# A change to a kernel

A Trainium2 kernel in raw Bass. Each change is traced through the code before it is run; then its result is given, and at the end why.

## The inputs

From the reference program:

~~~python
kernel_name = 'mk_prb_d1_jaxref_r4_306c30'
_drawn_inputs = setup_inputs
def setup_inputs(seed: int=0):
    np.random.seed(seed)
    _w = jnp.asarray
    def _L0_attn_setup():
        import jax, jax.numpy as jnp
        import numpy as np
        import math
        NH, NKV, D = (32, 8, 128)
        def _alibi_slopes(n):
            cp2 = 2 ** math.floor(math.log2(n))
            base = 2.0 ** (-8.0 / cp2)
            slopes = base ** np.arange(1, cp2 + 1, dtype=np.float32)
            if cp2 != n:
                extra_base = 2.0 ** (-4.0 / cp2)
                extra = extra_base ** np.arange(1, 1 + 2 * (n - cp2), 2, dtype=np.float32)
                slopes = np.concatenate([slopes, extra])
            return slopes.astype(np.float32)
        key = jax.random.key(seed)
        k1, k2, k3 = jax.random.split(key, 3)
        B, S, H = (4, 256, 1024)
        qkv_out = NH * D + 2 * NKV * D
        return {'hidden_states': jax.random.normal(k1, (B, S, H), jnp.float32) * 0.02, 'w_qkv': jax.random.normal(k2, (H, qkv_out), jnp.float32) * 0.02, 'w_o': jax.random.normal(k3, (NH * D, H), jnp.float32) * 0.02}
    _L0_attn_in = _L0_attn_setup()
    def _L0_ffn_setup():
        import jax, jax.numpy as jnp
        import numpy as np
        RANKS = (8, 16, 32, 64)
        TOPK = 1
        SCALING = 1.0 / 4
        key = jax.random.key(seed)
        ks = jax.random.split(key, 7)
        D_IN, D_OUT, MAX_R, N_RANKS = (1024, 1024, 64, len(RANKS))
        B_, S_ = (4, 512)
        return {'hidden_states': jax.random.normal(ks[0], (B_, S_, D_IN), jnp.float32), 'W': jax.random.normal(ks[1], (D_OUT, D_IN), jnp.float32) * 0.02, 'b': jax.random.normal(ks[2], (D_OUT,), jnp.float32) * 0.02, 'A': jax.random.normal(ks[3], (MAX_R, D_IN), jnp.float32) * 0.02, 'B': jnp.zeros((D_OUT, MAX_R), jnp.float32) + jax.random.normal(ks[4], (D_OUT, MAX_R), jnp.float32) * 0.02, 'gate_w': jax.random.normal(ks[5], (N_RANKS, D_IN), jnp.float32) * 0.02, 'gate_b': jax.random.normal(ks[6], (N_RANKS,), jnp.float32) * 0.02}
    _L0_ffn_in = _L0_ffn_setup()
    _d = {'L0_attn_hidden_states': _L0_attn_in['hidden_states'], 'L0_attn_w_qkv': _L0_attn_in['w_qkv'], 'L0_attn_w_o': _L0_attn_in['w_o'], 'L0_ffn_W': _L0_ffn_in['W'], 'L0_ffn_b': _L0_ffn_in['b'], 'L0_ffn_A': _L0_ffn_in['A'], 'L0_ffn_B': _L0_ffn_in['B'], 'L0_ffn_gate_w': _L0_ffn_in['gate_w'], 'L0_ffn_gate_b': _L0_ffn_in['gate_b']}
    _x0 = _d['L0_attn_hidden_states']
    _d['L0_attn_hidden_states'] = jax.random.normal(jax.random.fold_in(jax.random.key(seed), 1), (4, 512, 1024), dtype=_x0.dtype)
    del _x0
    return _d
def setup_inputs(seed=0):
    import zlib
    import numpy as np
    out = dict(_drawn_inputs(seed))
    spreads = {}
    factors = {'L0_ffn_b': 3.562, 'L0_ffn_gate_b': 25.518}
    for name, (base, spread) in spreads.items():
        noise = np.random.default_rng([zlib.crc32(name.encode()), seed]).standard_normal(out[name].shape)
        drawn = base * np.exp(spread * noise) if base else spread * noise
        out[name] = jnp.asarray(drawn.astype(out[name].dtype))
    for name, factor in factors.items():
        out[name] = (out[name] * factor).astype(out[name].dtype)
    return out
~~~

## The kernel

This version passes the check below. Parts that the changes do not touch are left out, as marked.

~~~python
from contextlib import ExitStack
import numpy as np
import concourse.bass as bass
from concourse import mybir
ALU = mybir.AluOpType
ACT = mybir.ActivationFunctionType
AX = mybir.AxisListType
F32 = mybir.dt.float32
F32R = mybir.dt.float32r
P = 128
HIDDEN = 1024
HEADS = 32
KV_HEADS = 8
G = HEADS // KV_HEADS
D = 128
BATCH = 4
SEQ = 512
# ... lines 18 to 26 left out
PAIRS = BATCH // 2
TT = 8
KT = 4
QT = SEQ // P
NP = QT * (QT + 1) // 2 * P
OFF = [P * (i * (i + 1) // 2) for i in range(QT)]
TOFF = {0: 0, 1: 512, 3: 896, 2: 1024}
MATRICES = 7
VALUES, KEYS, FFN, Q0, Q1, Q2, Q3 = range(MATRICES)
QUERIES = {Q0: 0, Q1: 1, Q2: 2, Q3: 3}
STEPS = 7
STARTS = (0, 1, 3)
LAST = Q3
TOTAL = PAIRS * MATRICES * STEPS
UNITS = BATCH * HEADS
EARLY = 6
SETS = UNITS // G
PARTS = 2 * STEPS
SHARES = (range(0, 4), range(4, 7), range(7, 11), range(11, 14))
OUT_SUMS = ((0, 3), (0, 2), (0, 6), (0, 4), (1, 3), (1, 2), (1, 6), (1, 4))
# ... lines 47 to 61 stand in the diff
        base = 16512
        def at(name, offset, shape, dt=F32):
            return nc.alloc_sbuf_tensor_at(name, shape, dt, offset=base + offset)
        def sem(name):
            return ctx.enter_context(nc.semaphore(name))
        K = 1024
        x_hi = at("x_hi", 0, [P, STEPS, KT, SEQ], F32R)
        x_lo = at("x_lo", 56 * K, [P, STEPS, KT, SEQ], F32R)
        x_raw = at("x_raw", 56 * K, [P, STEPS, KT, SEQ])
        w_hi = at("w_hi", 112 * K, [P, 3, 1024], F32R)
        w_lo = at("w_lo", 124 * K, [P, 3, 1024], F32R)
        raw = [at(f"raw{i}", (136 + 8 * i) * K, [P, KT * 512]) for i in range(4)]
        res_a = at("res_a", 168 * K, [P, 4, 512])
        res_b = at("res_b", 176 * K, [P, 4, 512])
        res_hi = at("res_hi", 184 * K, [P, 4, 512], F32R)
        lora_hi = at("lora_hi", 184 * K, [P, HIDDEN], F32R)
        lora_lo = at("lora_lo", 188 * K, [P, HIDDEN], F32R)
        lora_raw = at("lora_raw", 176 * K, [P, HIDDEN])
        rows = at("rows", 16 * K, [P, TT, HIDDEN])
        ag_raw = at("ag_raw", 192 * K, [P, 8 * AG])
        ag_hi = at("ag_hi", 192 * K + 2176, [P, 8 * AG], F32R)
        ag_lo = at("ag_lo", 192 * K + 4352, [P, 8 * AG], F32R)
        ag_rows = at("ag_rows", 192 * K + 6528, [P, 1024])
        ag_out = at("ag_out", 192 * K + 10624, [P, TT, AG])
        u_mask = at("u_mask", 192 * K, [P, TT, R])
        u_hi = at("u_hi", 192 * K + 2176, [P, 1024], F32R)
# ... lines 88 to 93 stand in the diff
        moments = at("moments", rest + 640, [P, TT, 2])
        rstd = at("rstd", rest + 704, [P, TT])
        root = at("root", rest + 736, [P, TT])
# ... lines 97 to 104 left out
        row_inv = at("row_inv", rest + 1632, [P, QT])
        d_mask = at("d_mask", rest + 1664, [P, QT, R])
# ... lines 107 to 121 stand in the diff
        op_raw = [at(f"op_raw{i}", place_, [P, 2, P]) for i, place_ in enumerate(places)]
        op_raw[6] = at("op_last", rest + 1664, [P, 2, P])
        acc = at("acc", 180 * K, [P, ACC_PLACES, 2, HIDDEN])
        qk_s = nc.dram_tensor("qk_s", (BATCH, HEADS + KV_HEADS, P, 2, SEQ), F32).ap()
# ... lines 126 to 131 stand in the diff
        score_bank = {3: ps_c[:, :], 2: ps_b[:, 0:3 * P], 0: ps_a[:, 0:P], 1: ps_a[:, 2 * P:4 * P]}
        score_rest = ps_a[:, P:2 * P]
# ... lines 134 to 160 left out
        s_bank = sem("s_bank")
# ... lines 162 to 187 left out
        s_u_hi = sem("s_u_hi")
        s_u_lo = sem("s_u_lo")
# ... lines 190 to 199 stand in the diff
        s_neg_max = sem("s_neg_max")
        s_exp = sem("s_exp")
# ... lines 202 to 211 left out
        s_fill = sem("s_fill")
# ... lines 213 to 215 left out
        def number(pr, m, st):
            return (pr * MATRICES + m) * STEPS + st
# ... lines 218 to 250 left out
        def unit(n):
            return n // (2 * G) % PAIRS, n // GROUP_UNITS, n // G % 2, n % G
        def fills(n):
            s, c = (n - 2) // G - 1, (n - 2) % G
            if s < 0 or s >= SETS:
                return []
            return [(s, part // STEPS, part % STEPS) for part in SHARES[c]]
        def shaped(n):
            s, c = (n - 1) // G - 1, (n - 1) % G
            if not 0 <= s < SETS:
                return s, [], []
            return s, [OUT_SUMS[i] for i in SUM_SHARES[c]], list(SHARES[c])
        def at_blocks(s, tile):
            one, two = at_raw[s % 2]
            first, second = slice(tile * P, (tile + 1) * P), slice((tile + 2) * P, (tile + 3) * P)
            return one[:, :, first], two[:, :, first], one[:, :, second], two[:, :, second]
        def op_source(s, part):
            tile, k = part // STEPS, part % STEPS
            b11, b21, _, b22 = at_blocks(s, tile)
# ... lines 270 to 295 stand in the diff
            sp.dma_start(ident[:, :], consts[:, SEQ:SEQ + P]).then_inc(s_ident, 16)
            def tokens(pr, t):
                if pr:
                    sp.wait_ge(s_bank, 4 * (number(pr - 1, LAST, t + 2) + 1))
                for j in range(2):
                    sp.dma_start(rows[:, 2 * t + j, :],
                                 x[bass.ds((pr * 2 + j) * SEQ + t * P, P), :]).then_inc(s_rows[2 * t + j], 16)
            def weights(pr, m, i, st):
# ... lines 304 to 309 stand in the diff
            tokens(0, 2)
            tokens(0, 3)
            for i in range(1, 4):
                weights(0, 0, i, None)
            for pr in range(PAIRS):
# ... lines 315 to 360 stand in the diff
                (pr, _, b, _), tile = unit(p // 2 * G), p % 2
                if p >= ACC_PLACES:
# ... lines 363 to 366 left out
            def put_out(p):
                (pr, g, b, _), tile = unit(p // 2 * G), p % 2
                sp.wait_ge(s_acc, STEPS * (p + 1))
                for half in range(2):
                    to = out if g == GROUPS - 1 else acc_s
# ... lines 372 to 385 left out
            sp.wait_ge(s_bank, 4 * (number(PAIRS - 1, LAST, 2) + 1))
            for n in range(UNITS):
# ... lines 388 to 397 left out
                sp.dma_start(q[:, n % 2].bitcast(F32), qk_s[pr * 2 + b, g * G + h]).then_inc(s_q[n % 2], 16)
                if h == 0:
                    if n >= 2 * G:
                        sp.wait_ge(s_o, (n - G) // 2)
                    sp.dma_start(v[:, s % 2].bitcast(F32),
                                 v_s[pr * 2 + b, g].rearrange("p l t d -> p l (t d)")).then_inc(s_v[s % 2], 16)
                if n == 0:
                    sp.wait_ge(s_bank, 4 * (number(PAIRS - 1, LAST, 4) + 1))
                    sp.dma_start(dist[:, :], consts[:, 0:SEQ]).then_inc(s_dist, 16)
# ... lines 407 to 410 left out
            for i in range(ACC_PLACES):
                sp.wait_ge(s_out[i], 32 * len(range(i, 2 * SETS, ACC_PLACES)))
        @block.gpsimd
        def _(pool):
            pool.dma_start(gbias[:, :], gate_b.partition_broadcast(P)).then_inc(s_const, 16)
            pool.dma_start(slopes[:, :], consts[:, SEQ + P:SEQ + P + HEADS]).then_inc(s_const, 16)
            pool.dma_start(lora_raw[0:LK, :], w_lora).then_inc(s_lora_raw, 16)
            def differences(pr, t):
                i, mine = pr * QT + t, slice(t * P, (t + 1) * P)
# ... lines 420 to 423 left out
                nc.gpsimd.tensor_tensor(t3, b22, t3, ALU.subtract).then_inc(s_t, 1)
                nc.gpsimd.tensor_tensor(t2, b22, t1, ALU.subtract).then_inc(s_t, 1)
                if pr and t == 0:
                    pool.wait_ge(s_bank, 4 * number(pr, VALUES, 0))
                pool.wait_ge(s_x_raw, 3 * i + 3)
                pool.wait_ge(s_t, 3 * i + 2)
                nc.gpsimd.tensor_tensor(t4, b21, t2, ALU.subtract).then_inc(s_t, 1)
            differences(0, 0)
            def store(m, pr, i, j, level, source, signal):
# ... lines 433 to 438 left out
                first = (HEADS if m == KEYS else 8 * QUERIES[m]) + 4 * i
# ... lines 440 to 444 left out
            for pr in range(PAIRS):
                for m in range(MATRICES):
# ... lines 447 to 455 left out
                    if m == FFN:
# ... lines 457 to 465 left out
                        pool.wait_ge(s_drain_v, drained(number(pr, m, 1), 3)[1])
# ... lines 467 to 469 left out
                        pool.wait_ge(s_drain_v, drained(number(pr, m, 4), 3)[1])
                        pool.dma_start(block_of(acc_s, pr, 1, 1), res_a[:, :, :]).then_inc(s_store_a, 16)
                        pool.wait_ge(s_drain_v, drained(number(pr, m, 5), 3)[1])
# ... lines 473 to 475 left out
                        pool.wait_ge(s_drain_v, drained(number(pr, m, 6), 3)[1])
# ... lines 477 to 486 left out
                    pool.wait_ge(s_drain_v, drained(number(pr, m, 6), 3)[1])
                    store(m, pr, 1, 0, 1, res_b[:, :, :], s_store_b)
                    if m == LAST and pr + 1 < PAIRS:
                        differences(pr + 1, 0)
            def out_sum(s, tile, k):
                b11, b21, b12, b22 = at_blocks(s, tile)
                to = op_raw[k][:, :, :]
                first, second = {3: (b12, b11), 2: (b22, op_raw[3][:, :, :]), 4: (b22, b12),
                                 6: (b21, op_raw[2][:, :, :])}[k]
                if k == 6 and (s or tile):
                    pool.wait_ge(s_op_lo, op_used(s, tile * STEPS + k))
                elif s or tile:
                    pool.wait_ge(s_fill, op_used(s, tile * STEPS + k))
                if k in (2, 6):
                    pool.wait_ge(s_op_sum, len(OUT_SUMS) * s + OUT_SUMS.index((tile, {2: 3, 6: 2}[k])) + 1)
                nc.gpsimd.tensor_tensor(to, first, second, ALU.subtract).then_inc(s_op_sum, 1)
            def out_low(s, part):
                if s or part >= STEPS:
                    pool.wait_ge(s_fill, op_used(s, part))
# ... lines 506 to 531 stand in the diff
                    if s == 0:
                        pool.wait_ge(s_bias, G)
                    pool.wait_ge(s_at_raw, G // 2 * (s + 1))
                for tile, k in new_sums:
# ... lines 536 to 543 stand in the diff
                (st_hi, st_lo), (mv_hi, mv_lo) = st, mv
                pe.matmul(to, st_hi, mv_hi, start=start, stop=False, skip_group_check=True)
                pe.matmul(to, st_hi, mv_lo, start=False, stop=False, skip_group_check=True)
                return pe.matmul(to, st_lo, mv_hi, start=False, stop=stop, skip_group_check=True)
            def operand(n, kt, s):
                _, m, st = place(n)
                slot, at_ = (2 * n + kt // 2) % 3, 512 * (kt % 2)
                if m in (VALUES, FFN):
                    mine, whole = slice(s * P, (s + 1) * P), slice(at_, at_ + 512)
                    return ((x_hi[:, st, kt, mine], x_lo[:, st, kt, mine]),
                            (w_hi[:, slot, whole], w_lo[:, slot, whole]))
                mine = slice(at_ + s * P, at_ + (s + 1) * P)
                return ((w_hi[:, slot, mine], w_lo[:, slot, mine]),
                        (x_hi[:, st, kt, :], x_lo[:, st, kt, :]))
# ... lines 558 to 562 left out
            def lora(to, s, half, operands):
                mine, cols = slice(s * P, (s + 1) * P), slice(half * 512, (half + 1) * 512)
# ... lines 565 to 569 left out
            def step(pr, m, st):
# ... lines 571 to 575 left out
                for kt in range(KT):
                    if kt % 2 == 0:
                        weights_ready(n, kt // 2)
                        if m == VALUES and st >= 2:
                            pe.wait_ge(s_x_lo, 10 * pr + 2 * (st - 2) + kt // 2 + 1)
                    if kt == 2:
                        between(pr, m, st)
                    for s in range(4):
# ... lines 584 to 596 left out
                        if kt == KT - 1:
                            last.then_inc(s_bank, 1)
            def turn(pr, t):
                for c, bank in enumerate(turned(pr, t)):
# ... lines 601 to 603 left out
                    if t == 0 and pr:
                        pe.wait_ge(*drained(number(pr, VALUES, 0) - 2, c))
                    if t == 1 and pr:
                        pe.wait_ge(*drained(number(pr, VALUES, 0) - 1, c))
# ... lines 608 to 615 left out
            def first_tile(pr, t):
# ... lines 617 to 627 left out
                last.then_inc(s_bank, 1)
# ... lines 629 to 686 left out
            def scores(n):
# ... lines 688 to 691 left out
                for c, i in enumerate((3, 2, 0, 1)):
# ... lines 693 to 696 left out
                    cut, keys = slice(i * P, (i + 1) * P), slice(0, (i + 1) * P)
# ... lines 698 to 721 left out
            def attend(n):
                s, first = n // G, n - 1
                if first % G == 0:
                    pe.wait_ge(s_v[s % 2], 16 * (s // 2 + 1))
                pe.wait_ge(s_pt_lo, 3 * n + 3)
                if first >= 2:
                    pe.wait_ge(s_at_raw, first // 2)
                for half, js in enumerate(((0, 1), (0, 1, 3, 2))):
                    for j in js:
                        tile = slice(j * P, (j + 1) * P)
                        since, until = max(2 * half, j), 2 * half + 2
                        cols = slice(TOFF[j] + (since - j) * P, TOFF[j] + (until - j) * P)
                        to = o_banks[half][:, :].rearrange("p (u c) -> p u c", u=2)[:, :, (since - 2 * half) * P:2 * P]
                        last = product(to, (v[:, s % 2, 0, tile], v[:, s % 2, 1, tile]),
                                       (pt_hi[:, :, cols], pt_lo[:, :, cols]), j == 0, j == js[-1])
                last.then_inc(s_o, 1)
            def fill_in(s, tile, k):
# ... lines 739 to 752 stand in the diff
            for pr in range(PAIRS):
                first_step(pr)
                for m in range(MATRICES):
                    for st in range(1 if m == VALUES else 0, STEPS):
                        after_between(pr, m, st)
                        step(pr, m, st)
            for n in range(UNITS + G + 2):
# ... lines 760 to 764 left out
                if n == 1:
                    pe.wait_ge(*drained(TOTAL - 2, 3))
                    for s in range(4):
                        pe.wait_ge(*drained(TOTAL - 1, s))
# ... lines 769 to 777 left out
        def _(act):
            def high(to, source, signal):
                nc.scalar.activation(to, source, ACT.Copy).then_inc(signal, 1)
            def weights(n, half):
# ... lines 782 to 785 left out
                if before >= 0:
                    if before % 2:
                        act.wait_ge(s_bank, 4 * (before // 2 + 1))
# ... lines 789 to 806 left out
            def turned_tile(pr, t):
                i, mine = pr * QT + t, slice(t * P, (t + 1) * P)
# ... lines 809 to 814 left out
            def second_tile(pr, t):
                i, mine = pr * QT + t, slice(t * P, (t + 1) * P)
# ... lines 817 to 831 left out
            def leave(n):
# ... lines 833 to 835 left out
                if st in (0, 2, 3):
# ... lines 837 to 841 left out
                    for s in range(4):
                        act.wait_ge(s_bank, 4 * n + s + 1)
                        high(res[:, s, :], bank_of(n, s)[:, :], s_drain_a)
                    return
                i = {1: 0, 4: 1, 5: 2, 6: 3}[st]
                if st == 6:
                    act.wait_ge(s_store_h, stores_h(pr, m, 3))
                    act.wait_ge(s_res_lo, 3 * plain(pr, m) + 3)
                    for s in range(4):
                        act.wait_ge(s_bank, 4 * n + s + 1)
# ... lines 852 to 901 left out
            def outputs(n):
                s = n // G
                act.wait_ge(s_o, (n + 1) // 2)
                if s >= 2:
                    act.wait_ge(s_op_lo, PARTS * (s - 1))
# ... lines 907 to 909 left out
                for half, bank in enumerate(o_banks):
                    last = nc.scalar.activation(at_raw[s % 2][n % G // 2][:, :, half * 2 * P:(half + 1) * 2 * P],
# ... lines 912 to 919 left out
            def out_high(s, part):
                k = part % STEPS
                if s or part >= STEPS:
                    act.wait_ge(s_fill, op_used(s, part))
                if k in (0, 1, 5):
                    act.wait_ge(s_at_raw, G // 2 * (s + 1))
# ... lines 926 to 939 stand in the diff
            turned_tile(0, 0)
            normalised(0, 1)
# ... lines 942 to 945 left out
            for pr in range(PAIRS):
                operands(pr)
                for m in range(MATRICES):
                    for st in range(STEPS):
                        n = number(pr, m, st)
                        weights(n + 1, 0)
                        later_operand(pr, m, st, 0)
                        if m or st:
# ... lines 954 to 962 stand in the diff
                if 3 <= n < UNITS + 2 and n % 2:
                    outputs(n - 2)
# ... lines 965 to 970 left out
                        exponential(n, c)
                for part in new:
# ... lines 973 to 980 stand in the diff
            def link(ins):
                links[0] += 1
                ins.then_inc(s_link, 1)
                dve.wait_ge(s_link, links[0])
            def low(to, source, high, signal):
                nc.vector.tensor_tensor(to, source, high.bitcast(F32), ALU.subtract).then_inc(signal, 1)
            def weights(n, half):
                if n >= TOTAL:
                    return
                dve.wait_ge(s_w_hi, split(n, half))
                low(w_lo[:, (2 * n + half) % 3, :], raw[WEIGHT[place(n)[2]]][:, half * 1024:(half + 1) * 1024],
                    w_hi[:, (2 * n + half) % 3, :], s_w_lo)
            def deviation(pr, t):
# ... lines 994 to 1003 left out
                nc.vector.tensor_scalar(root[:, two], moments[:, two, 1], EPS, None, ALU.add).then_inc(s_var, 1)
# ... lines 1005 to 1015 left out
            def turned_tile(pr, t):
                i, mine = pr * QT + t, slice(t * P, (t + 1) * P)
                b11 = in_tiles(turned(pr, t)[0])
                dve.wait_ge(s_x_raw, 3 * i + 1)
                nc.vector.tensor_tensor(x_raw[:, 3, :, mine], x_raw[:, 4, :, mine], b11, ALU.subtract).then_inc(s_t1, 1)
                dve.wait_ge(s_x0_hi, i + 1)
                low(x_lo[:, 0, :, mine], b11, x_hi[:, 0, :, mine], s_x0_lo)
            def second_tile(pr, t):
                i, mine = pr * QT + t, slice(t * P, (t + 1) * P)
# ... lines 1025 to 1035 left out
            def later_operand(pr, m, st, half):
# ... lines 1037 to 1039 left out
                part = slice(2 * half, 2 * half + 2)
                low(x_lo[:, st + 1, part, :], x_raw[:, st + 1, part, :], x_hi[:, st + 1, part, :], s_x_lo)
            def weight_sums(pr, m, st):
                a11, a12, a21, a22 = (r[:, :] for r in raw)
                g = pr * MATRICES + m
                if st == 0:
                    dve.wait_ge(s_raw[2], 16 * (g + 1))
                    dve.wait_ge(s_raw[3], 16 * (2 * g + 1))
                    nc.vector.tensor_tensor(a22, a21, a22, ALU.add).then_inc(s_sum, 1)
                    dve.wait_ge(s_sum, sums(pr, m) + 1)
                    nc.vector.tensor_tensor(a21, a11, a21, ALU.subtract).then_inc(s_sum, 1)
                    dve.wait_ge(s_w_lo, split(number(pr, m, 0), 1))
                    dve.wait_ge(s_sum, sums(pr, m) + 2)
                    nc.vector.tensor_tensor(a11, a22, a11, ALU.subtract).then_inc(s_sum, 1)
                if st == 1:
                    dve.wait_ge(s_w_lo, split(number(pr, m, 1), 1))
                    dve.wait_ge(s_sum, sums(pr, m) + 3)
                    nc.vector.tensor_tensor(a12, a12, a11, ALU.subtract).then_inc(s_sum, 1)
            def add(res, n, s):
                dve.wait_ge(s_bank, 4 * n + s + 1)
                nc.vector.tensor_tensor(res[:, s, :], bank_of(n, s)[:, :], res[:, s, :], ALU.add).then_inc(s_drain_v, 1)
            def leave(n):
# ... lines 1062 to 1078 left out
                if st == 6:
                    dve.wait_ge(s_store_b, stores_r(pr, m, 1))
                    for s in range(4):
                        dve.wait_ge(s_last_hi, 4 * plain(pr, m) + s + 1)
                        low(res_b[:, s, :], bank_of(n, s)[:, :], res_hi[:, s, :], s_drain_v)
# ... lines 1084 to 1146 left out
            def gate_scores():
# ... lines 1148 to 1151 left out
                nc.vector.tensor_tensor(d, z, gate_col[:, 0].unsqueeze(2).to_broadcast([P, TT, E]),
                                        ALU.subtract).then_inc(s_gate, 1)
# ... lines 1154 to 1164 left out
            def gate_masks():
# ... lines 1166 to 1179 left out
                nc.vector.tensor_tensor(d_mask[:, :, :], u_mask[:, 0:QT, :], u_mask[:, QT:TT, :],
                                        ALU.subtract).then_inc(s_u, 1)
            def bias_of(h):
                nc.vector.tensor_scalar(bias[:, h, :], dist[:, :], slopes[:, h:h + 1], None, ALU.mult).then_inc(s_bias, 1)
            def next_bias(g, h):
                dve.wait_ge(s_bias, (g - 1) * G + h + 1)
                nc.vector.tensor_scalar(bias[:, h, :], bias[:, h, :], slopes[:, g * G + h:g * G + h + 1], None,
                                        ALU.mult).then_inc(s_bias, 1)
            def maxima(n):
                pr, g, b, h = unit(n)
                dve.wait_ge(s_bias, g * G + h + 1)
                if n >= 2:
                    dve.wait_ge(s_pt, 3 * (n - 1))
                for c, i in enumerate(SCORES):
# ... lines 1194 to 1196 left out
                    if i == 1:
                        first = probs[:, n % 2, 0:P]
                        nc.vector.tensor_tensor(first, score_rest, bias[:, h, SEQ - P:SEQ], ALU.add).then_inc(s_rest, 1)
# ... lines 1200 to 1202 left out
                    nc.vector.tensor_tensor_reduce(
                        out=to, in0=score_bank[i], in1=added, scale=-SCALE, scalar=3e38,
                        op0=ALU.add, op1=ALU.min, accum_out=neg_max[:, i:i + 1]).then_inc(s_neg_max, 1)
# ... lines 1206 to 1219 left out
            def transposed(n):
                for i, (ps, to, width) in enumerate(t_banks):
                    dve.wait_ge(s_pt_hi, 3 * n + i + 1)
                    low(pt_lo[:, n % 2, to:to + width], ps[:, 0:width], pt_hi[:, n % 2, to:to + width], s_pt_lo)
            def add_fill(s, tile, k):
                p = 2 * s + tile
                f = STEPS * p + k
                half, second = {0: (0, 0), 1: (0, 0), 2: (0, 1), 3: (1, 1), 4: (1, 1), 5: (0, 1), 6: (1, 0)}[k]
                dve.wait_ge(s_acc_in[p % ACC_PLACES], 32 * (p // ACC_PLACES + 1))
                dve.wait_ge(s_fill, f + 1)
                before = f - {1: 1, 4: 1, 5: 3}.get(k, 7)
                if before >= 0:
# ... lines 1232 to 1243 stand in the diff
            reciprocals(0, 1)
            turned_tile(0, 0)
# ... lines 1246 to 1249 left out
            for pr in range(PAIRS):
                operands(pr)
                for m in range(MATRICES):
                    for st in range(STEPS):
                        n = number(pr, m, st)
# ... lines 1255 to 1259 left out
                            weight_sums(pr, m, st)
                        if m or st:
# ... lines 1262 to 1272 stand in the diff
                if 1 <= n < UNITS:
                    maxima(n)
                for f in todo[:1]:
# ... lines 1276 to 1289 stand in the diff
    dist = np.where(rel >= 0, np.sqrt(np.maximum(rel, 0).astype(np.float32)), np.float32(MASKED))
    slopes = np.float32(2.0 ** (-8.0 / HEADS)) ** np.arange(1, HEADS + 1, dtype=np.float32)
    ratios = slopes.astype(np.float64)
    ratios[G:] = ratios[G:] / ratios[:-G]
    ratios[:G] /= -SCALE
# ... lines 1295 to 1298 left out
def kernel(L0_attn_hidden_states, L0_attn_w_qkv, L0_attn_w_o, L0_ffn_W, L0_ffn_b, L0_ffn_A, L0_ffn_B,
# ... lines 1300 to 1305 left out
    matrices = {VALUES: w_qkv[:, 5], KEYS: w_qkv[:, 4], FFN: np.asarray(L0_ffn_W).T,
                Q0: w_qkv[:, 0], Q1: w_qkv[:, 1], Q2: w_qkv[:, 2], Q3: w_qkv[:, 3]}
# ... lines 1308 to 1323 left out
~~~

## The check

Each version is built for the chip and then run in the instruction-level simulator with its race detector on. The run must end, and the outputs must be finite and agree with the reference within bounds. A version can fail by a data race, a semaphore race, a deadlock, NaN or inf, wrong values, a read of memory that it has not written, or a refusal by the build. The simulator fills memory that was never written with NaN and refuses most reads of bytes that still belong to an earlier tile.

## Change 1, to the kernel above

~~~diff
--- before.py
+++ after.py
@@ -47,15 +47,13 @@
 SUM_SHARES = (range(0, 3), range(3, 4), range(4, 7), range(7, 8))
 GROUPS = KV_HEADS
 GROUP_UNITS = SETS // GROUPS * G
-WO_SUMS = (4, 2, 5, 3)
-WO_SUMS_IN = {6: (4, 2), 7: (5,), 8: (3,)}
-WO_HIGHS = (1, 2, 0, 6, 3, 4, 5)
-HIGHS_IN = {6: (1,), 7: (2,), 8: (0, 6), 9: (3, 4), 10: (5,)}
-WO_LOWS = (1, 0, 6, 2, 3, 4, 5)
-LOWS_EARLY = {9: (2,), 10: (4,)}
-LOWS_LAST = {6: (1,), 8: (0, 6), 9: (3,), 10: (5,)}
-WO_PLACES = 9
-WO_TURNS = (2, 1, 3, 0, 4, 6, 5)
+QUARTERS = 4 * KV_HEADS
+JOBS = QUARTERS * STEPS
+WO_ORDER = (6, 1, 0, 4, 2, 5, 3)
+STEP_JOBS = (0, 5, 4, 7, 7, 4, 3)
+LAST_JOBS = (1, 5, 4, 7, 4, 2, 0)
+SLOTS = 4
+WO_PLACES = 11
 ACC_PLACES = 3
 def block_program(nc, x, w_all, w_o, w_ag, w_lora, gate_b, consts, out):
     with ExitStack() as ctx:
@@ -88,6 +86,8 @@
         u_lo = at("u_lo", 192 * K + 6528, [P, 1024], F32R)
         d_hi = at("d_hi", 192 * K, [P, 512], F32R)
         d_lo = at("d_lo", 192 * K + 10624, [P, 512], F32R)
+        wp_raw = [at(f"wp_raw{i}", (192 + i) * K, [P, 256]) for i in range(4)]
+        wp = at("wp", 196 * K, [P, SLOTS, 2, 256], F32R)
         rest = 192 * K + 12800
         ident = at("ident", rest, [P, P])
         stats = at("stats", rest + 512, [P, 2, 2, 6])
@@ -107,15 +107,13 @@
         q = at("q", 0, [P, 2, 2, SEQ], F32R)
         k = at("k", 8 * K, [P, 2, 2, SEQ], F32R)
         v = at("v", 16 * K, [P, 2, 2, SEQ], F32R)
-        wo_raw = [at(f"wo_raw{i}", (24, 28, 42, 46)[i] * K, [P, 1024]) for i in range(4)]
         at_raw = [[at(f"at_raw{i}{j}", ((50, 165), (169, 173))[i][j] * K, [P, 2, SEQ]) for j in range(2)] for i in range(2)]
         dist = at("dist", 32 * K, [P, SEQ])
-        bias = at("bias", 34 * K, [P, G, SEQ])
+        bias = at("bias", 24 * K, [P, G, SEQ])
         probs = at("probs", 56 * K, [P, 2, NP])
         pt_hi = at("pt_hi", 66 * K, [P, 2, NP], F32R)
         pt_lo = at("pt_lo", 76 * K, [P, 2, NP], F32R)
-        wo = at("wo", 86 * K, [P, WO_PLACES, 2, 1024], F32R)
-        wo_sum = at("wo_sum", 86 * K, [P, WO_PLACES, 2, 1024])
+        wo = [at(f"wo{i}", place_ * K, [P, 2, 1024], F32R) for i, place_ in enumerate((*range(86, 158, 8), 34, 42))]
         op_hi = at("op_hi", 158 * K, [P, STEPS, 2, P], F32R)
         places = [i * K for i in (177, 178, 179, 54, 55, 32, 33)]
         op_lo = [at(f"op_lo{i}", place_, [P, 2, P], F32R) for i, place_ in enumerate(places)]
@@ -126,6 +124,7 @@
         v_s = nc.dram_tensor("v_s", (BATCH, KV_HEADS, P, 2, QT, D), F32).ap()
         acc_s = nc.dram_tensor("acc_s", (TOKENS, HIDDEN), F32).ap()
         lora_s = nc.dram_tensor("lora_s", (2, LK, HIDDEN), F32).ap()
+        wo_s = nc.dram_tensor("wo_s", (KV_HEADS, STEPS, P, 2, 1024), F32).ap()
         banks = [ctx.enter_context(nc.psum_tensor(f"ps{i}", [P, 512], F32)) for i in range(8)]
         ps_c, ps_b, ps_a, ps_t0, ps_t1, ps_o = banks[0:6]
         fill = banks[6:8]
@@ -190,10 +189,12 @@
         s_q = [sem(f"s_q{i}") for i in range(2)]
         s_k = [sem(f"s_k{i}") for i in range(2)]
         s_v = [sem(f"s_v{i}") for i in range(2)]
-        s_wo_raw = [sem(f"s_wo_raw{i}") for i in range(4)]
-        s_wo_sum = sem("s_wo_sum")
-        s_wo_hi = sem("s_wo_hi")
-        s_wo_lo = sem("s_wo_lo")
+        s_wp_raw = [sem(f"s_wp_raw{i}") for i in range(4)]
+        s_wp_sum = sem("s_wp_sum")
+        s_wp_hi = sem("s_wp_hi")
+        s_wp_lo = sem("s_wp_lo")
+        s_wp_out = [sem(f"s_wp_out{i}") for i in range(SLOTS)]
+        s_wo = [sem(f"s_wo{i}") for i in range(STEPS)]
         s_bias = sem("s_bias")
         s_scores = sem("s_scores")
         s_rest = sem("s_rest")
@@ -270,26 +271,28 @@
             return {0: b11, 1: b21, 5: b22}.get(k, op_raw[k][:, :, :])
         def op_used(s, part):
             return PARTS * s + part - STEPS + 1
-        def making(n, table):
-            group, place_ = (n + G) // GROUP_UNITS, (n + G) % GROUP_UNITS
-            return [(group, i) for i in table.get(place_, ())] if group < GROUPS else []
-        def summed(group, step):
-            return len(WO_SUMS) * group + WO_SUMS.index(step) + 1
-        def made(group, step):
-            return STEPS * group + WO_HIGHS.index(step) + 1
-        def low_made(group, step):
-            return STEPS * group + WO_LOWS.index(step) + 1
+        def jobs(pr, m, st, part=None):
+            if m not in QUERIES:
+                return []
+            first, count = 0, 0
+            for m_ in range(Q0, m + 1):
+                for st_ in range(STEPS if m_ < m else st + 1):
+                    first += count
+                    count = (LAST_JOBS if m_ == LAST else STEP_JOBS)[st_]
+            per_pair = JOBS // PAIRS
+            mine = [pr * per_pair + j for j in range(first, min(first + count, per_pair))]
+            half = (len(mine) + 1) // 2
+            return mine if part is None else mine[:half] if part == 0 else mine[half:]
+        def wp_source(step):
+            return wp_raw[{0: 0, 1: 1, 6: 3, 4: 2, 2: 3, 5: 1, 3: 0}[step]][:, :]
         def wo_place(group, step):
-            return (STEPS * group + WO_TURNS.index(step)) % WO_PLACES
+            return (STEPS * group + step) % WO_PLACES
         def used(group, step):
-            turn_ = STEPS * group + WO_TURNS.index(step) - WO_PLACES
+            turn_ = STEPS * group + step - WO_PLACES
             if turn_ < 0:
-                return s_bank, 4 * TOTAL
+                return None
             last = SETS // GROUPS * (turn_ // STEPS + 1) - 1
-            return s_fill, PARTS * last + STEPS + WO_TURNS[turn_ % STEPS] + 1
-        def wo_source(group, step):
-            return {0: wo_raw[0][:, :], 1: wo_raw[1][:, :], 6: wo_raw[3][:, :], 4: wo_raw[2][:, :],
-                    5: wo_raw[1][:, :]}.get(step, wo_sum[:, wo_place(group, step), 1])
+            return PARTS * last + STEPS + turn_ % STEPS + 1
         block = ctx.enter_context(nc.Block())
         @block.sync
         def _(sp):
@@ -304,6 +307,28 @@
                 if st is not None:
                     sp.wait_ge(s_w_lo, split(number(pr, m, 0) + st, 1))
                 sp.dma_start(raw[i][:, :], w_all[m, i]).then_inc(s_raw[i], 16)
+            def quarter(c, i):
+                group, part = c // 4, c % 4
+                head = group * G + 2 * (i % 2) + part // 2
+                first = (i // 2) * 512 + (part % 2) * 256
+                sp.dma_start(wp_raw[i][:, :], w_o[bass.ds(head * P, P), first:first + 256]).then_inc(s_wp_raw[i], 16)
+            def operands_out(pr, m, st, part_=None):
+                if m == Q0 and st == 0:
+                    sp.wait_ge(s_bank, 4 * (number(pr, FFN, STEPS - 1) + 1))
+                    for i in range(4):
+                        quarter(pr * QUARTERS // PAIRS, i)
+                for j in jobs(pr, m, st, part_):
+                    c, i = j // STEPS, j % STEPS
+                    part = slice(c % 4 * 256, (c % 4 + 1) * 256)
+                    sp.wait_ge(s_wp_lo, j + 1)
+                    sp.dma_start(wo_s[c // 4, WO_ORDER[i], :, :, part], wp[:, j % SLOTS].bitcast(F32)
+                                 ).then_inc(s_wp_out[j % SLOTS], 16)
+                    if i >= 3 and (c + 1) % (QUARTERS // PAIRS):
+                        sp.wait_ge(s_wp_sum, 4 * (c + 1))
+                        quarter(c + 1, {3: 2, 4: 3, 5: 1, 6: 0}[i])
+            def operands_are_out(count):
+                for i in range(SLOTS):
+                    sp.wait_ge(s_wp_out[i], 16 * len(range(i, count, SLOTS)))
             tokens(0, 0)
             tokens(0, 1)
             weights(0, 0, 0, None)
@@ -315,46 +340,61 @@
                 for m in range(MATRICES):
                     if m == VALUES:
                         sp.wait_ge(s_xt, 2 * TT * (pr + 1))
+                        operands_are_out(JOBS // PAIRS * pr)
                         sp.dma_start(ag_raw[:, :], w_ag).then_inc(s_ag_raw, 16)
                     follow = None if pr == PAIRS - 1 and m == MATRICES - 1 else (m + 1) % MATRICES
+                    operands_out(pr, m, 0)
+                    operands_out(pr, m, 1, 0)
                     if follow is not None:
                         sp.wait_ge(s_sum, sums(pr, m) + 4)
                         sp.wait_ge(s_w_lo, split(number(pr, m, 2), 1))
                         sp.dma_start(raw[0][:, :], w_all[follow, 0]).then_inc(s_raw[0], 16)
+                    operands_out(pr, m, 1, 1)
+                    operands_out(pr, m, 2, 0)
                     sp.wait_ge(s_w_lo, split(number(pr, m, 3), 1))
                     sp.dma_start(raw[3][:, :], w_all[m, 3]).then_inc(s_raw[3], 16)
                     if m == LAST and follow is not None:
                         tokens(pr + 1, 0)
+                    operands_out(pr, m, 2, 1)
+                    operands_out(pr, m, 3, 0)
                     if follow is not None:
                         sp.wait_ge(s_w_lo, split(number(pr, m, 4), 1))
                         sp.dma_start(raw[2][:, :], w_all[follow, 2]).then_inc(s_raw[2], 16)
                         if m == LAST:
                             tokens(pr + 1, 1)
+                    operands_out(pr, m, 3, 1)
+                    operands_out(pr, m, 4, 0)
+                    if follow is not None:
                         sp.wait_ge(s_w_lo, split(number(pr, m, 5), 1))
                         sp.dma_start(raw[1][:, :], w_all[follow, 1]).then_inc(s_raw[1], 16)
                         if m == LAST:
                             tokens(pr + 1, 2)
+                    operands_out(pr, m, 4, 1)
+                    operands_out(pr, m, 5, 0)
+                    if follow is not None:
                         sp.wait_ge(s_w_lo, split(number(pr, m, 6), 1))
                         sp.dma_start(raw[3][:, :], w_all[follow, 3]).then_inc(s_raw[3], 16)
                         if m == LAST:
                             tokens(pr + 1, 3)
-            def out_block(group, i):
-                half, pair = i // 2, i % 2
-                head = group * G + 2 * pair
-                sp.dma_start(wo_raw[i][:, :].rearrange("p (h c) -> p h c", h=2),
-                             w_o[bass.ds(head * P, 2 * P), half * 512:(half + 1) * 512].rearrange("(h p) c -> p h c", p=P)
-                             ).then_inc(s_wo_raw[i], 16)
+                    operands_out(pr, m, 5, 1)
+                    operands_out(pr, m, 6)
+            def out_operand(group, step):
+                if used(group, step) is not None:
+                    sp.wait_ge(s_fill, used(group, step))
+                sp.dma_start(wo[wo_place(group, step)][:, :, :].bitcast(F32), wo_s[group, step]).then_inc(s_wo[step], 16)
             def out_weights(n):
                 if n in (1, 2):
-                    sp.wait_ge(s_bank, 4 * TOTAL)
-                    for i in ((0, 2), (1, 3))[n - 1]:
-                        out_block(0, i)
-                group = n // GROUP_UNITS
-                if n % GROUP_UNITS == 2 * G + 2 and group + 1 < GROUPS:
-                    sp.wait_ge(s_wo_lo, STEPS * (group + 1))
-                    sp.wait_ge(s_wo_sum, len(WO_SUMS) * (group + 1))
-                    for i in range(4):
-                        out_block(group + 1, i)
+                    if n == 1:
+                        sp.wait_ge(s_bank, 4 * TOTAL)
+                        operands_are_out(JOBS)
+                    for step in (range(0, 4), range(4, STEPS))[n - 1]:
+                        out_operand(0, step)
+                group, since = n // GROUP_UNITS, n % GROUP_UNITS
+                if since == 6 and group:
+                    for step in range(4, STEPS):
+                        out_operand(group, step)
+                if since in range(10, 14) and group + 1 < GROUPS:
+                    out_operand(group + 1, since - 10)
             def sums_home(pr, b, t):
                 return bass.ds((pr * TT + b * QT + t) * P, P)
             def take_in(p):
@@ -506,26 +546,6 @@
                 pool.wait_ge(s_op_hi, PARTS * s + part + 1)
                 nc.gpsimd.tensor_tensor(op_lo[part % STEPS][:, :, :], op_source(s, part),
                                         op_hi[:, part % STEPS].bitcast(F32), ALU.subtract).then_inc(s_op_lo, 1)
-            def wo_sums(group, step):
-                a11, a12, a21, a22 = (r[:, :] for r in wo_raw)
-                s2, s1 = (wo_source(group, i) for i in (2, 3))
-                to, first, second, op = {4: (a21, a11, a21, ALU.subtract), 2: (s2, a22, a21, ALU.subtract),
-                                         5: (a12, a12, s2, ALU.subtract), 3: (s1, s2, a11, ALU.add)}[step]
-                if step == 4:
-                    pool.wait_ge(s_wo_raw[0], 16 * (group + 1))
-                    pool.wait_ge(s_wo_raw[2], 16 * (group + 1))
-                if step == 2:
-                    pool.wait_ge(s_wo_raw[3], 16 * (group + 1))
-                if step in (2, 3):
-                    pool.wait_ge(*used(group, step))
-                if step != 4:
-                    pool.wait_ge(s_wo_sum, summed(group, 4 if step == 2 else 2))
-                if step == 5:
-                    pool.wait_ge(s_wo_lo, low_made(group, 1))
-                for i in range(4):
-                    cut = slice(i * 256, (i + 1) * 256)
-                    last = nc.gpsimd.tensor_tensor(to[:, cut], first[:, cut], second[:, cut], op)
-                last.then_inc(s_wo_sum, 1)
             for n in range(UNITS + G + 2):
                 s, new_sums, new = shaped(n)
                 if new_sums:
@@ -536,8 +556,6 @@
                     out_sum(s, tile, k)
                 for part in new:
                     out_low(s, part)
-                for group, step in making(n, WO_SUMS_IN):
-                    wo_sums(group, step)
         @block.tensor
         def _(pe):
             def product(to, st, mv, start, stop):
@@ -739,14 +757,14 @@
                 f = PARTS * s + tile * STEPS + k
                 home = wo_place(s // (SETS // GROUPS), k)
                 if s % (SETS // GROUPS) == 0 and tile == 0:
-                    pe.wait_ge(s_wo_lo, low_made(s // (SETS // GROUPS), k))
+                    pe.wait_ge(s_wo[k], 16 * (s // (SETS // GROUPS) + 1))
                 pe.wait_ge(s_op_lo, f + 1)
                 if f >= 2:
                     pe.wait_ge(s_acc, f - 1)
                 for kt in range(2):
                     cols = slice(kt * 512, (kt + 1) * 512)
                     last = product(fill[f % 2][:, :], (op_hi[:, k, kt, :], op_lo[k][:, kt, :]),
-                                   (wo[:, home, 0, cols], wo[:, home, 1, cols]), kt == 0 and k in STARTS, kt == 1)
+                                   (wo[home][:, 0, cols], wo[home][:, 1, cols]), kt == 0 and k in STARTS, kt == 1)
                 last.then_inc(s_fill, 1)
             pe.wait_ge(s_ident, 16)
             turn(0, 0)
@@ -926,14 +944,15 @@
                 else:
                     act.wait_ge(s_op_sum, len(OUT_SUMS) * s + OUT_SUMS.index((part // STEPS, k)) + 1)
                 high(op_hi[:, k], op_source(s, part), s_op_hi)
-            def out_split(group, step):
-                act.wait_ge(*used(group, step))
-                if step in WO_SUMS:
-                    act.wait_ge(s_wo_sum, summed(group, step))
+            def job(j):
+                c, step = j // STEPS, WO_ORDER[j % STEPS]
+                if j >= SLOTS:
+                    act.wait_ge(s_wp_out[j % SLOTS], 16 * (j // SLOTS))
+                if step in (0, 1, 6):
+                    act.wait_ge(s_wp_raw[{0: 0, 1: 1, 6: 3}[step]], 16 * (c + 1))
                 else:
-                    i = {0: 0, 1: 1, 6: 3}[step]
-                    act.wait_ge(s_wo_raw[i], 16 * (group + 1))
-                high(wo[:, wo_place(group, step), 0], wo_source(group, step), s_wo_hi)
+                    act.wait_ge(s_wp_sum, 4 * c + (4, 2, 5, 3).index(step) + 1)
+                high(wp[:, j % SLOTS, 0], wp_source(step), s_wp_hi)
             deviation(0, 0)
             normalised(0, 0)
             deviation(0, 1)
@@ -954,9 +973,13 @@
                             leave(n - 1)
                         gate_ends(pr, m, st)
                         later_operand(pr, m, st, 1)
+                        for j in jobs(pr, m, st, 0):
+                            job(j)
                         weights(n + 1, 1)
                         gate_parts(pr, m, st)
                         ahead(pr, m, st)
+                        for j in jobs(pr, m, st, 1):
+                            job(j)
                 leave(number(pr, MATRICES - 1, STEPS - 1))
             for n in range(UNITS + G + 2):
                 s, _, new = shaped(n)
@@ -973,8 +996,6 @@
                     out_high(s, part)
                 if EARLY <= n < UNITS:
                     normalise(n)
-                for part in making(n, HIGHS_IN):
-                    out_split(*part)
         @block.vector
         def _(dve):
             links = [0]
@@ -1232,12 +1253,23 @@
                     dve.wait_ge(s_acc, before + 1)
                 to = acc[:, p % ACC_PLACES, second, half * 512:(half + 1) * 512]
                 nc.vector.tensor_tensor(to, fill[f % 2][:, :], to, ALU.add).then_inc(s_acc, 1)
-            def out_split(group, step):
-                dve.wait_ge(s_wo_hi, made(group, step))
-                if step == 2:
-                    dve.wait_ge(s_wo_sum, len(WO_SUMS) * (group + 1))
-                home = wo_place(group, step)
-                low(wo[:, home, 1], wo_source(group, step), wo[:, home, 0], s_wo_lo)
+            def job(j):
+                c, i = j // STEPS, j % STEPS
+                dve.wait_ge(s_wp_hi, j + 1)
+                if WO_ORDER[i] in (2, 3, 4, 5):
+                    dve.wait_ge(s_wp_sum, 4 * c + (4, 2, 5, 3).index(WO_ORDER[i]) + 1)
+                low(wp[:, j % SLOTS, 1], wp_source(WO_ORDER[i]), wp[:, j % SLOTS, 0], s_wp_lo)
+                if i != 2:
+                    return
+                a11, a12, a21, a22 = (r[:, :] for r in wp_raw)
+                dve.wait_ge(s_wp_raw[2], 16 * (c + 1))
+                nc.vector.tensor_tensor(a21, a11, a21, ALU.subtract).then_inc(s_wp_sum, 1)
+                dve.wait_ge(s_wp_lo, j + 1)
+                dve.wait_ge(s_wp_sum, 4 * c + 1)
+                nc.vector.tensor_tensor(a22, a22, a21, ALU.subtract).then_inc(s_wp_sum, 1)
+                dve.wait_ge(s_wp_sum, 4 * c + 2)
+                nc.vector.tensor_tensor(a12, a12, a22, ALU.subtract).then_inc(s_wp_sum, 1)
+                nc.vector.tensor_tensor(a11, a22, a11, ALU.add).then_inc(s_wp_sum, 1)
             deviation(0, 0)
             reciprocals(0, 0)
             deviation(0, 1)
@@ -1262,11 +1294,15 @@
                             results(n - 1)
                         gate_ends(pr, m, st)
                         later_operand(pr, m, st, 1)
+                        for j in jobs(pr, m, st, 0):
+                            job(j)
                         weights(n + 1, 1)
                         if st == 0:
                             weight_sums(pr, m, st)
                         gate_parts(pr, m, st)
                         ahead(pr, m, st)
+                        for j in jobs(pr, m, st, 1):
+                            job(j)
                 leave(number(pr, MATRICES - 1, STEPS - 1))
             for n in range(UNITS + G + 2):
                 todo = fills(n)
@@ -1276,14 +1312,10 @@
                     add_fill(*f)
                 if 1 <= n <= UNITS:
                     transposed(n - 1)
-                for part in making(n, LOWS_EARLY):
-                    out_split(*part)
                 if n < UNITS:
                     inverses(n)
                 for f in todo[1:]:
                     add_fill(*f)
-                for part in making(n, LOWS_LAST):
-                    out_split(*part)
 def constants():
     row = np.arange(P)[:, None]
     rel = row - (np.arange(SEQ)[None, :] - (SEQ - P))
~~~

### Trace

1. The hunks, in order.
- Constants: the `WO_*` and `HIGHS_IN`/`LOWS_*` tables go. `QUARTERS` = 32, `JOBS` = 224, `STEP_JOBS`, `LAST_JOBS`, `SLOTS` = 4 and `WO_PLACES` = 11 arrive.
- SBUF: new `wp_raw` and `wp`; `wo_raw` and `wo_sum` go; `bias` moves to 24K; `wo` becomes 11 tensors.
- DRAM: new `wo_s`.
- Semaphores: the `s_wp_*` set and `s_wo[7]` replace `s_wo_raw/sum/hi/lo`.
- Helpers: `jobs`, `wp_source`, `wo_place`, `used`.
- Sync: `quarter`, `operands_out`, `operands_are_out`, `out_operand`, interleaved with the weight loads.
- Pool: `wo_sums` is removed.
- PE: `fill_in` waits on `s_wo[k]` and reads `wo[home]`.
- Scalar and vector: `job(j)` is called in the projection phase; `out_split` is removed.

2. Extents. `wp_raw` is 192K to 196K. `wp` is 4·2·256·4 = 8 KiB, 196K to 204K, and `rest` is at 204.5K. `bias` is 8 KiB, 24K to 32K, between `v` (16K to 24K) and `dist` (32K). `wo` takes nine places over 86K to 158K (`op_hi` starts at 158K), then 34K to 42K and 42K to 50K (`at_raw` starts at 50K). `dist` and the `op_lo` tiles at 32K and 33K end by 34K. Nothing live during attention collides by these sums.

3. Is the job count right? `STEP_JOBS` sums to 30, three times 90. `LAST_JOBS` offers 23 against the 22 left of `per_pair` = 112. In Q3 step 5, `first` = 90+21 = 111, and `min(113, 112)` leaves job 111 only. Jobs 0..111 and 112..223 each occur once, and the two halves of a list meet without overlap.

4. Does the arithmetic keep its meaning? In `quarter`, part p loads head `group*G + 2*(i%2) + p//2` and columns `(i//2)*512 + (p%2)*256`. The removed `out_block` put head h, column c at h·512+c, so column block 256·p is the same data. The vector engine computes a21 = a11−a21, a22 = a22−a21, a12 = a12−a22, a11 = a22+a11. These are the removed steps 4, 2, 5 and 3, and `wp_source` names raw 2, 3, 1 and 0 for them.

5. Are the originals overwritten too early? The order is 6, 1, 0, then the sums at i = 2. a21 is not an original operand. The later three sums follow `dve.wait_ge(s_wp_lo, j + 1)`, and `s_wp_hi` ≥ j+1 covers the scalar reads of raw 3, 1 and 0. The first sum reads a11 and a21: a11 is covered because the scalar engine waited `s_wp_raw[0]` before that `s_wp_hi`; a21 has `s_wp_raw[2]`. The waits 4c+1 and 4c+2 separate the dependent sums. The last two read a22 and write different tiles; a11's earlier sum reader finished at 4c+1. No vector read relies on queue order, which the Trainium skill's VectorE page says would not be enough.

6. Reload. At i = 3, 4, 5, 6 the sync queue has `s_wp_lo` ≥ j+1 and `s_wp_sum` ≥ 4(c+1), then loads raw 2, 3, 1, 0: exactly the tiles whose last use was that job. For c = 15 the modulus suppresses it, and pair 1 starts at `quarter(16, i)`. Scalar waits 16·(c+1) = 272 there, the 17th load. Each tile's next load follows its consumers, so no two loads share a semaphore in flight.

7. Slots. Job 4 waits `s_wp_out[0]` ≥ 16, job 223 waits `s_wp_out[3]` ≥ 16·55 = 880. Vector's low write follows `s_wp_hi`. The next DMA on a slot follows the previous completion through scalar and vector, as the DMA page's one-semaphore-per-slot warning asks.

8. Can the `wp` area clash with gate data at 192K? Initial quarters wait for `4 * (number(pr, FFN, STEPS - 1) + 1)`, after FFN's matmuls. The inner gate and lora lines are left out. Going back, `ag_raw` waits `operands_are_out(112*pr)`; for pair 1 each slot must have 28 DMAs, 448. All raw reads are earlier still. The later gate tiles derive from `ag_raw`.

9. Could sync deadlock amid the weights? For Q-step 1, sync handles jobs (1,0), then waits `s_w_lo` of step 2's second half. Vector does jobs (1,0) before `weights(n + 1, 1)`: the same order. Jobs (1,1) come after it on both. A job j needing the DMA of j−4 needs only an earlier sync position. A quarter crossing a part needs only earlier jobs.

10. The tokens are a harder case. `tokens(1, 0)` waits for LAST step 2 on PE while jobs (2,1) are still unsent. PE step 2 needs weights split in iteration 1 and drains done by iteration 1 or 2's `leave`; both stand before jobs (2,1) in scalar and vector. `ahead` also stands before them. At t = 3, step 5 is awaited after jobs (5,0); (5,1) is empty. No cycle appears in the printed order; the bodies of `ahead` and `between` are left out.

11. Operand reloads. Group 0 takes places 0..6 at n = 1, 2 after `s_bank` ≥ 4·TOTAL and all 56 DMAs per slot, so every `wo_s` byte is written and x, w and raw are idle. Group 1 steps 0..3 take fresh places 7..10. Step 4 reuses place 0: `used` = 14·3+7+0+1 = 50, set 3 tile 1 k 0, the last reader. PE reaches it at n = 20; sync asks at n = 22; set 4's parts 4..6 are filled at n = 23. Group 2 step 0 takes place 3, waits 53, asked at n = 26. Group 7 steps 4..6 come at n = 118, inside the loop.

12. Could two loads share `s_wo[k]`? Group 1 step 0 is issued at n = 10 with no `used` wait; group 0's load is awaited by PE at n = 6. The link from PE back to sync is the per-unit `q` reuse wait, whose lines are left out. `q` has two slots, so reusing one at n = 9 must follow scores issued after unit 6's fills. No printed line contradicts that.

13. Bias at 24K covers x_hi step 3. `dist` is loaded after LAST step 4, and bias reads `dist`, so step 3 is free. The new spot is released earlier than the old one, which reached into step 5.

14. `acc` (180K, 24 KiB) covers `wp_raw` and `wp`. Raw reads are finished before sync leaves the projections, by `s_wp_lo`. The last `wp` output DMAs are awaited at n = 1. The place of `take_in(2)` is left out; the first fill is at n = 6. This remains open but narrow.

15. Legality: `wo` is F32R written by a bitcast DMA from `wo_s`, whose values were written as F32R. DMA shapes are [P,2,256] and [P,2,1024]. No PSUM operand is added. Semaphores grow by 11; the full total cannot be formed.

16. Removed waits: pool and scalar lose `s_bank` waits through `used`. `op_hi` and `op_lo` still follow `s_at_raw`, hence `s_o`, hence PE past all projections.

17. Weighing: no certain fault is found. The riskiest new access is the reuse of the 192K area, closed for the gate by the FFN `s_bank` wait and `operands_are_out`, and only partly visible for `acc`. The forecast is a pass, with a data race there as the first alternative.

Verdict before the run: it passes the check (chance of passing: 85 in 100).

### Result

The version passed the check.

## Why change 1 passed

A near version deadlocked:

~~~text
DeadlockException: Deadlock detected!
simulate(): machine quiescent with 47 timeline(s) still parked — deadlock:
  core 0 I-19486: parked on SemWait { wait: SyncWait { sync_type: semaphore, id: 172, ant_name: Some("s_wp_raw3"), wait_mode: sem_ge_imm, wait_value: Some(112), wait_reg: None }, receive_overhead_ns: 8 }
  core 0 I-1999: parked on SemWait { wait: SyncWait { sync_type: semaphore, id: 137, ant_name: Some("s_res_hi"), wait_mode: sem_ge_imm, wait_value: Some(11), wait_reg: None }, receive_overhead_ns: 8 }
[cut]
~~~

From that version to this one (the hunks that bear on the fault; 2 others are left out):

~~~diff
--- before.py
+++ after.py
@@ -313,10 +313,10 @@
                 first = (i // 2) * 512 + (part % 2) * 256
                 sp.dma_start(wp_raw[i][:, :], w_o[bass.ds(head * P, P), first:first + 256]).then_inc(s_wp_raw[i], 16)
-            def operands_out(pr, m, st):
+            def operands_out(pr, m, st, part_=None):
                 if m == Q0 and st == 0:
                     sp.wait_ge(s_bank, 4 * (number(pr, FFN, STEPS - 1) + 1))
                     for i in range(4):
                         quarter(pr * QUARTERS // PAIRS, i)
-                for j in jobs(pr, m, st):
+                for j in jobs(pr, m, st, part_):
                     c, i = j // STEPS, j % STEPS
                     part = slice(c % 4 * 256, (c % 4 + 1) * 256)
@@ -345,14 +345,17 @@
                     follow = None if pr == PAIRS - 1 and m == MATRICES - 1 else (m + 1) % MATRICES
                     operands_out(pr, m, 0)
+                    operands_out(pr, m, 1, 0)
                     if follow is not None:
                         sp.wait_ge(s_sum, sums(pr, m) + 4)
                         sp.wait_ge(s_w_lo, split(number(pr, m, 2), 1))
                         sp.dma_start(raw[0][:, :], w_all[follow, 0]).then_inc(s_raw[0], 16)
-                    operands_out(pr, m, 1)
+                    operands_out(pr, m, 1, 1)
+                    operands_out(pr, m, 2, 0)
                     sp.wait_ge(s_w_lo, split(number(pr, m, 3), 1))
                     sp.dma_start(raw[3][:, :], w_all[m, 3]).then_inc(s_raw[3], 16)
                     if m == LAST and follow is not None:
                         tokens(pr + 1, 0)
-                    operands_out(pr, m, 2)
+                    operands_out(pr, m, 2, 1)
+                    operands_out(pr, m, 3, 0)
                     if follow is not None:
                         sp.wait_ge(s_w_lo, split(number(pr, m, 4), 1))
@@ -360,5 +363,6 @@
                         if m == LAST:
                             tokens(pr + 1, 1)
-                    operands_out(pr, m, 3)
+                    operands_out(pr, m, 3, 1)
+                    operands_out(pr, m, 4, 0)
                     if follow is not None:
                         sp.wait_ge(s_w_lo, split(number(pr, m, 5), 1))
~~~

The easiest break was the sync queue's interleaving of operand stores with weight loads. Scalar and vector run the first half of a step's jobs before `weights(n + 1, 1)`, so sync must serve that half before it waits for those weights. `operands_out(pr, m, 3, 0)` now stands before `sp.wait_ge(s_w_lo, split(number(pr, m, 4), 1))`.

The near version called `operands_out(pr, m, 3)` only after that wait. Its parked wait for `s_wp_raw3` at 112 = 16·7 means c = 6, step 6: job 42.

In Q1, step 3 holds jobs 39 to 45, and its first half is 39 to 42. Job 39 is c = 5, i = 4; sync's store of it is followed by `quarter(c + 1, ...)`, the reload of raw 3 that job 42 awaits. Sync waited for step 4's `s_w_lo`. Vector posts that only after its first-half jobs, and job 42 there needs the scalar engine's `s_wp_hi`. The cycle closes.

Q0 escapes: its step 3 runs first-half jobs 9 to 12, and job 14, the next to wait for a reload of raw 3, falls in the second half. The `s_res_hi` line is likely a consequence. The rule comes from the code: a queue's blocking wait must not precede work that the awaited engine needs first.

On a chip. No chip run of this version is shown, and a pass in the simulator leaves that open.

The trace in hindsight. Step 9 decided it: sync takes each first half before the weight wait, in vector's own order, and a reload needs only earlier jobs. It worked Q-step 1, whereas the near version's cycle first closes at Q1 step 3, job 42; its general sentence covers that too. The pass settles, for the simulator, the open place of `take_in(2)` in step 14 and the possible cycle of step 10. Steps 8, 10, 12 and 14 rested partly on left-out lines: the gate bodies, `ahead` and `between`, the `q` reuse wait, and the call place of `take_in`. No second fault was claimed.

To carry over. When one queue interleaves stores and reloads with waits on another engine's progress, list both queues' orders and check every trip where a reload's producer and consumer fall in the same part, not only the first trip.
